# A change to a kernel

A Trainium2 kernel in raw Bass. Each change is traced through the code before it is run; then its result is given, and at the end why.

## The inputs

From the reference program:

~~~python
kernel_name = 'mk_seq_preln_d1_jaxref_r8_125019'
_drawn_inputs = setup_inputs
def setup_inputs(seed: int=0):
    np.random.seed(seed)
    _w = jnp.asarray
    def _L0_attn_setup():
        import jax, jax.numpy as jnp
        import numpy as np
        B, S, HID = (1, 256, 512)
        NH, NKV = (32, 8)
        HD = HID // NH
        GROUPS = NH // NKV
        ROPE_THETA = 10000.0
        def _rope_cos_sin(seq_len, head_dim, dtype=jnp.float32):
            inv_freq = 1.0 / ROPE_THETA ** (jnp.arange(0, head_dim, 2, dtype=jnp.float32) / head_dim)
            t = jnp.arange(seq_len, dtype=jnp.float32)
            freqs = jnp.outer(t, inv_freq)
            emb = jnp.concatenate([freqs, freqs], axis=-1)
            return (jnp.cos(emb).astype(dtype), jnp.sin(emb).astype(dtype))
        def _rotate_half(x):
            x1, x2 = jnp.split(x, 2, axis=-1)
            return jnp.concatenate([-x2, x1], axis=-1)
        def _apply_rope(x, cos, sin):
            return x * cos[None, None] + _rotate_half(x) * sin[None, None]
        key = jax.random.key(seed)
        k1, k2, k3, k4, k5 = jax.random.split(key, 5)
        return {'hidden_states': jax.random.normal(k1, (B, S, HID), jnp.float32), 'Wq': jax.random.normal(k2, (NH * HD, HID), jnp.float32) * 0.02, 'Wk': jax.random.normal(k3, (NKV * HD, HID), jnp.float32) * 0.02, 'Wv': jax.random.normal(k4, (NKV * HD, HID), jnp.float32) * 0.02, 'Wo': jax.random.normal(k5, (HID, NH * HD), jnp.float32) * 0.02}
    _L0_attn_in = _L0_attn_setup()
    def _L0_ffn_setup():
        import jax, jax.numpy as jnp
        import numpy as np
        HIDDEN = 512
        INTER = 1376
        key = jax.random.key(seed)
        k0, k1, k2, k3 = jax.random.split(key, 4)
        scale_h = 1.0 / np.sqrt(HIDDEN)
        scale_i = 1.0 / np.sqrt(INTER)
        return {'x': jax.random.normal(k0, (4, 32, HIDDEN), dtype=jnp.float32), 'w_gate': jax.random.normal(k1, (INTER, HIDDEN), dtype=jnp.float32) * scale_h, 'w_up': jax.random.normal(k2, (INTER, HIDDEN), dtype=jnp.float32) * scale_h, 'w_down': jax.random.normal(k3, (HIDDEN, INTER), dtype=jnp.float32) * scale_i}
    _L0_ffn_in = _L0_ffn_setup()
    _d = {'L0_attn_hidden_states': _L0_attn_in['hidden_states'], 'L0_attn_Wq': _L0_attn_in['Wq'], 'L0_attn_Wk': _L0_attn_in['Wk'], 'L0_attn_Wv': _L0_attn_in['Wv'], 'L0_attn_Wo': _L0_attn_in['Wo'], 'L0_ffn_w_gate': _L0_ffn_in['w_gate'], 'L0_ffn_w_up': _L0_ffn_in['w_up'], 'L0_ffn_w_down': _L0_ffn_in['w_down']}
    _x0 = _d['L0_attn_hidden_states']
    _d['L0_attn_hidden_states'] = jax.random.normal(jax.random.fold_in(jax.random.key(seed), 1), (2, 1024, 512), dtype=_x0.dtype)
    del _x0
    return _d
def setup_inputs(seed=0):
    import zlib
    import numpy as np
    out = dict(_drawn_inputs(seed))
    spreads = {}
    factors = {'L0_attn_Wq': 8.0, 'L0_attn_Wk': 8.0, 'L0_attn_Wv': 2.691, 'L0_attn_Wo': 2.788}
    for name, (base, spread) in spreads.items():
        noise = np.random.default_rng([zlib.crc32(name.encode()), seed]).standard_normal(out[name].shape)
        drawn = base * np.exp(spread * noise) if base else spread * noise
        out[name] = jnp.asarray(drawn.astype(out[name].dtype))
    for name, factor in factors.items():
        out[name] = (out[name] * factor).astype(out[name].dtype)
    return out
~~~

## The kernel

This version passes the check below. Parts that the changes do not touch are left out, as marked.

~~~python
from contextlib import ExitStack
import concourse.bass as bass
from concourse import mybir
ALU = mybir.AluOpType
ACT = mybir.ActivationFunctionType
F32 = mybir.dt.float32
F32R = mybir.dt.float32r
BF16 = mybir.dt.bfloat16
P = 128
HID = 512
KT = HID // P
BATCH, SEQ = 2, 1024
TOK = BATCH * SEQ
TT = TOK // P
ST = SEQ // P
NH, NKV = 32, 8
HD = HID // NH
GH = NH // NKV
QROWS, KROWS = NH * HD, NKV * HD
QK = QROWS + KROWS
QKV = QK + KROWS
QKT = QK // P
NG = BATCH * NKV
PARTS = 3
STACK = 6 * HD
STACKM = STACK + PARTS
INTER = 1376
IT = -(-INTER // P)
CT = 4
CW = CT * P
EPS = 1e-5
SCALE = HD ** -0.5
NEG = -3.0e38
def wait(engine, sem, value):
    if not (isinstance(value, int) and value <= 0):
        engine.wait_ge(sem, value)
def wait_apart(engine, sem, value, passed):
    if not (isinstance(value, int) and value <= 0):
        engine.wait_ge(sem, value)
        if not isinstance(value, int):
            engine.sem_inc(passed, 1)
def identity(engine, sem, tensor, n):
    engine.memset(tensor[:, :], 0.0).then_inc(sem, 1)
    engine.wait_ge(sem, n + 1)
    engine.affine_select(out=tensor[:, :], in_=tensor[:, :], compare_op=ALU.not_equal, fill=1.0, base=0,
                         pattern=[[-1, P]], channel_multiplier=1).then_inc(sem, 1)
def over_tiles(engine, step):
    for t in range(-2, 4):
        step(t, t % 2)
    with engine.Fori(2, TT // 2 - 1) as pair:
        step(2 * pair, 0)
        step(2 * pair + 1, 1)
    for t in range(TT - 2, TT + 2):
        step(t, t % 2)
def exists(t):
    return not isinstance(t, int) or 0 <= t < TT
# ... lines 57 to 61 left out
    def sb(self, name, shape, dt):
        return self.ctx.enter_context(self.nc.sbuf_tensor(name, shape, dt))
    def sem(self, name):
        return self.ctx.enter_context(self.nc.semaphore(name))
class ForB(Between):
    SLOTS = 3
    LOADS = PARTS * (PARTS + 1) + 1
    def __init__(self, nc, ctx):
        super().__init__(nc, ctx)
        self.v_all = self.sb("v_all", [P, NG, ST, 2 * HD], F32)
# ... lines 72 to 80 stand in the diff
        for m in range(PARTS):
            for r in range(PARTS - m):
                sp.dma_start(self.q_stack[slot][rows:rows + HD, :, :],
                             q_parts[m, bass.ds(n * GH * HD, GH * HD), :].rearrange("(h d) t -> d h t", d=HD)
                             ).then_inc(done, 16)
                sp.dma_start(self.k_stack[slot][rows:rows + HD, :], k_parts[r, bass.ds(n * HD, HD), :]).then_inc(done, 16)
                rows += HD
# ... lines 88 to 103 stand in the diff
        self.up_hi = self.sb("up_hi", [P, 2 * KT, INTER], F32R)
        self.up_lo = self.sb("up_lo", [P, 2 * KT, INTER], F32R)
        self.xn_raw = self.sb("ffn_xn_raw", [P, KT, CW], F32)
        self.xn_hi = self.sb("ffn_xn_hi", [P, 2, KT, CW], F32R)
        self.xn_lo = self.sb("ffn_xn_lo", [P, 2, KT, CW], F32R)
def phase_a(nc, x, wqkv_t, cos_t, sin_t, q_parts, k_parts, for_b):
    v_all, parts, parts_out = for_b.v_all, for_b.parts, for_b.parts_out
    with ExitStack() as ctx:
        def sb(name, shape, dt):
            return ctx.enter_context(nc.sbuf_tensor(name, shape, dt))
        def ps(name, shape):
# ... lines 115 to 121 stand in the diff
        sin = sb("a_sin", [P, TT, HD], F32)
        ident = sb("a_ident", [P, P], F32)
        x_in = sb("a_x_in", [P, 2, HID], F32)
# ... lines 125 to 128 left out
        eps = sb("a_eps", [P, 1], F32)
        xn = sb("a_xn", [P, 2, HID], F32)
        xn_hi = sb("a_xn_hi", [P, 2, HID], F32R)
        xn_lo = sb("a_xn_lo", [P, 2, HID], F32R)
# ... lines 133 to 135 left out
        rest = sb("a_rest", [P, 2, QK], F32)
# ... lines 137 to 147 stand in the diff
        var_done = sem("a_var_done")
# ... lines 149 to 152 left out
        xn_hi_done = sem("a_xn_hi_done")
        passed = sem("a_passed")
        xn_lo_done = sem("a_xn_lo_done")
# ... lines 156 to 166 left out
        def tok(t):
            return bass.ds(t * P, P)
        def store(engine, b):
            for done in (part0_done, part1_done, part2_done):
                engine.wait_ge(done, ST * (b + 1))
            for m in range(PARTS):
# ... lines 173 to 175 left out
                engine.dma_start(k_parts[m, b * KROWS:(b + 1) * KROWS, :],
                                 parts[:, m, QROWS // P, at]).then_inc(parts_out[b], 16)
        @block.sync
# ... lines 179 to 185 stand in the diff
            def load(t, s):
                sp.wait_ge(xn_done, t - 1)
                sp.dma_start(x_in[:, s, :], x[tok(t), :]).then_inc(x_loaded[s], 16)
# ... lines 189 to 196 left out
            sp.wait_ge(ones_set, 1)
            sp.wait_ge(v_done, ST)
# ... lines 199 to 202 left out
        def _(pool):
# ... lines 204 to 209 stand in the diff
                wait(pool, rt_done, t - 1)
                pool.tensor_tensor(roped[:, s, :], by_cos[:, s, :], by_sin[:, s, :], ALU.add).then_inc(roped_done, 1)
            def last_part(t, s):
                pool.wait_ge(part1_done, t + 1)
                pool.tensor_tensor(parts[:, 2, :, tok(t)], rest[:, s, :].rearrange("p (c t) -> p c t", c=QKT),
                                   parts[:, 1, :, tok(t)], ALU.subtract).then_inc(part2_done, 1)
            def step(t, s):
                if exists(t - 2):
                    last_part(t - 2, s)
                if exists(t):
                    add(t, s)
            over_tiles(pool, step)
        @block.scalar
        def _(act):
# ... lines 224 to 243 left out
            def second_part(t, s):
                act.wait_ge(rest_done, t + 1)
                act.activation(parts[:, 1, :, tok(t)], rest[:, s, :].rearrange("p (c t) -> p c t", c=QKT),
                               ACT.Copy).then_inc(part1_done, 1)
            def step(t, s):
                if exists(t + 1):
                    hi(t + 1, 1 - s)
                if exists(t - 2):
                    first_parts(t - 2, s)
# ... lines 253 to 261 stand in the diff
                    values(t - 1, 1 - s)
            act.wait_ge(pool_const, 3)
            act.wait_ge(ones_set, 1)
            over_tiles(act, step)
        @block.vector
        def _(dve):
# ... lines 268 to 310 left out
            def step(t, s):
                if exists(t + 2):
                    first_moments(t + 2, s)
                if exists(t + 1):
                    lo(t + 1, 1 - s)
                if exists(t + 2):
                    moments(t + 2, s)
                if exists(t - 2):
                    remainder(t - 2, s)
                if exists(t + 2):
                    normalise(t + 2, s)
# ... lines 322 to 328 stand in the diff
                    rotate(t, s)
            over_tiles(dve, step)
        @block.tensor
        def _(pe):
            def x_transposes(t, s):
                pe.wait_ge(xn_done, t + 1)
                wait(pe, xn_lo_done, t - 1)
                for k in range(KT):
                    mm = pe.transpose(xt_ps[:, s, k * P:(k + 1) * P], xn[:, s, k * P:(k + 1) * P], ident[:, :])
                mm.then_inc(xt_done, 1)
            def products(t, s):
# ... lines 340 to 344 left out
                for c0, c1 in ((0, QROWS), (QROWS, QKV)):
                    n = 0
                    for k in range(KT):
                        for a, w in ((xn_hi, w_hi), (xn_hi, w_lo), (xn_lo, w_hi)):
                            mm = pe.matmul(qkv_ps[:, s, c0:c1], a[:, s, k * P:(k + 1) * P], w[:, k, c0:c1],
# ... lines 350 to 352 left out
            def r_transposes(t, s):
                pe.wait_ge(roped_done, t + 1)
                wait(pe, rest_done, t)
                for c in range(QKT):
                    mm = pe.transpose(rt_ps[:, c * P:(c + 1) * P], roped[:, s, c * P:(c + 1) * P], ident[:, :])
                mm.then_inc(rt_done, 1)
            def step(t, s):
                if exists(t + 1):
                    x_transposes(t + 1, 1 - s)
                if exists(t - 2):
                    r_transposes(t - 2, s)
                if exists(t):
                    if isinstance(t, int) and t == 0:
                        pe.wait_ge(w_lo_ready, KT)
# ... lines 367 to 373 stand in the diff
    SLOTS, LOADS = for_b.SLOTS, for_b.LOADS
    HALF = SEQ // 2
    CHUNKS = [(hf, j) for hf in range(2) for j in range((hf + 1) * ST // 2)]
    NC = len(CHUNKS)
# ... lines 378 to 383 stand in the diff
            self.n, self.slot, self.turn = SLOTS * p + k, k % SLOTS, p + k // SLOTS
        def next(self, by=1):
            return At(self.p, self.k + by)
        def has(self, by=1):
            return not isinstance(self.n, int) or self.n + by < NG
    def start_of(c):
        hf, j = CHUNKS[c]
# ... lines 391 to 428 left out
    with ExitStack() as ctx:
        def sb(name, shape, dt):
            return ctx.enter_context(nc.sbuf_tensor(name, shape, dt))
        def ps(name, shape, dt=F32):
            return ctx.enter_context(nc.psum_tensor(name, shape, dt))
# ... lines 434 to 445 stand in the diff
        neg_max = sb("b_neg_max", [P, PARTS, UNITS], BF16)
        neg_max_t = sb("b_neg_max_t", [PARTS * UNITS, P], BF16)
        o_sb = sb("b_o_sb", [P, 2, HALF], F32)
        max_ps = ps("b_max_ps", [P, 2 * SEQ])
# ... lines 450 to 458 stand in the diff
        turned = sem("b_turned")
        turn_copied = sem("b_turn_copied")
        neg_in = sem("b_neg_in")
        scores_exp = sem("b_scores_exp")
# ... lines 463 to 468 stand in the diff
        dve_passed = sem("b_dve_passed")
        pool_passed = sem("b_pool_passed")
        o_stored = [sem(f"b_o_stored{s}") for s in range(2)]
# ... lines 472 to 474 left out
        def _(sp):
            def neg_rows(g):
                sp.wait_ge(turn_copied, g.n + 1)
                for m in range(PARTS):
                    sp.dma_start(q_stack[g.slot][STACK + m:STACK + m + 1, :, :].rearrange("m h (i t) -> m (h i) t", t=P),
# ... lines 480 to 488 stand in the diff
                    for_b.load(sp, g2.n, g2.slot, q_parts, k_parts)
                if not (isinstance(g.n, int) and g.n == 0):
                    store(g.next(-1), 1)
                store(g, 0)
                if g.has(1):
                    neg_rows(g.next(1))
# ... lines 495 to 521 stand in the diff
                pool.wait_ge(max_read, UNITS * (g.n + 1))
                wait_apart(pool, turned, g.n, pool_passed)
                pool.tensor_scalar(ng[:, 0, :], mx, -1.0, None, ALU.mult).then_inc(neg_done, 1)
                wait_apart(pool, neg_done, base + 1, pool_passed)
                pool.tensor_tensor(rs[:, 0, :], mx, ng[:, 0, :], ALU.add).then_inc(neg_done, 1)
                wait_apart(pool, neg_done, base + 2, pool_passed)
                pool.tensor_scalar(ng[:, 1, :], rs[:, 0, :], -1.0, None, ALU.mult).then_inc(neg_done, 1)
# ... lines 529 to 535 left out
            def step(g):
                if g.has(1):
                    split(g.next(1))
            over_groups(pool, step)
        @block.scalar
        def _(act):
            def copy_turn(g):
                act.wait_ge(turned, g.n + 1)
                wait(act, neg_in, 16 * PARTS * g.n)
# ... lines 545 to 551 stand in the diff
                    q0, w = start_of(c)
                    for h in range(GH):
                        i = c * GH + h
                        act.wait_ge(scores_exp, GH * NC * g.n + i + 1)
# ... lines 556 to 566 left out
            over_groups(act, step)
# ... lines 568 to 574 stand in the diff
                b0 = HALF * banks_of(u)[0]
                dve.wait_ge(scores_max, UNITS * g.n + u + 1)
                wait_apart(dve, max_read, UNITS * g.n + u - 3, dve_passed)
                dve.tensor_tensor_reduce(masked[:, u % 4, 0:w], max_ps[:, b0:b0 + w], mask[:, SEQ - w:], 1.0, NEG,
                                         ALU.add, ALU.max, maxima[:, g.slot, h * ST + i:h * ST + i + 1]).then_inc(max_read, 1)
            for u in range(UNITS):
                unit(At(0, 0), u)
# ... lines 582 to 587 stand in the diff
                            unit(g.next(by), u)
            over_groups(dve, step)
        @block.tensor
        def _(pe):
# ... lines 592 to 624 left out
            def times_values(g, c):
# ... lines 626 to 631 left out
                for h in range(GH):
                    mm = pe.matmul(o_ps[h * 2 * HD:(h + 1) * 2 * HD, o0:o0 + w], v_here[g.slot][:, j, :],
# ... lines 634 to 636 left out
            def step(g):
                for c in range(NC):
                    for h in range(GH):
                        exp_scores(g, c, h)
                        for kind, by, u in PLAN[c * GH + h]:
                            if kind == "u" and g.has(by):
                                max_scores(g.next(by), u)
                            if kind == "t" and g.has(by):
                                turn(g.next(by), g.next(by + 1) if g.has(by + 1) else None)
                    if c >= 2:
# ... lines 647 to 655 stand in the diff
                max_scores(At(0, 1), u)
# ... lines 657 to 662 left out
def split_weights(pool, pieces, loaded, hi_ready, lo_ready):
    def load(k):
        wait(pool, lo_ready, k - 1)
        pool.dma_start(pieces[k][1], pieces[k][0]).then_inc(loaded[k % 2], 16)
    load(0)
    for k, (_, raw, hi, lo) in enumerate(pieces):
        if k + 1 < len(pieces):
            load(k + 1)
        pool.wait_ge(loaded[k % 2], 16 * (k // 2 + 1))
# ... lines 672 to 678 stand in the diff
            return ctx.enter_context(nc.sbuf_tensor(name, shape, dt))
        def ps(name, shape):
# ... lines 681 to 695 stand in the diff
        std = sb("c_std", [P, 2, 1], F32)
# ... lines 697 to 714 stand in the diff
        x1_done = sem("c_x1_done")
# ... lines 716 to 721 left out
        xt_copied = sem("c_xt_copied")
        xn_loaded = sem("c_xn_loaded")
# ... lines 724 to 750 stand in the diff
                sp.wait_ge(xt_stored[s], 8 * TT)
        @block.gpsimd
# ... lines 753 to 777 stand in the diff
                act.activation(std[:, s, :], mean_var[:, s, 1:2], ACT.Sqrt, bias=eps[:, :]).then_inc(std_done, 1)
            def out(t, s):
                act.wait_ge(xt_done, t + 1)
                if isinstance(t, int):
# ... lines 782 to 788 stand in the diff
            def store_xt(t, s):
                act.wait_ge(xt_copied, t + 1)
                act.dma_start(xn_t[:, tok(t)].rearrange("(k p) t -> p k t", p=P),
                              xt_sb[:, s, :].rearrange("p (k t) -> p k t", k=KT)).then_inc(xt_stored[s], 16)
            def step(t, s):
                if exists(t + 1):
                    hi(t + 1, 1 - s)
                if exists(t - 2):
                    out(t - 2, s)
                if exists(t - 1):
                    std_of(t - 1, 1 - s)
# ... lines 800 to 822 stand in the diff
                dve.wait_ge(x_loaded[s], twice(s, t))
                if isinstance(t, int):
                    wait(dve, x1_stored[s], 16 * (t // 2))
# ... lines 826 to 832 stand in the diff
                dve.bn_stats(stats[:, s, :], x1_sb[:, s, :]).then_inc(stats_done, 1)
# ... lines 834 to 836 left out
            def normalise(t, s):
                dve.wait_ge(std_done, t + 1)
                dve.reciprocal(rstd[:, s, :], std[:, s, :]).then_inc(rstd_done, 1)
                dve.wait_ge(rstd_done, t + 1)
                wait(dve, xt_done, t - 1)
                dve.tensor_scalar(xn[:, s, :], x1_sb[:, s, :], mean_var[:, s, 0:1], rstd[:, s, :],
                                  ALU.subtract, ALU.mult).then_inc(xn_done, 1)
# ... lines 844 to 897 stand in the diff
                    products(t, s)
            pe.wait_ge(pool_const, 2)
            over_tiles(pe, step)
def phase_d(nc, wd_t, x1, xn_t, out, for_d, from_c):
    NCH = TT // CT
    SPLIT_AT = 4
    def rows(i):
        return min(P, INTER - i * P)
    with ExitStack() as ctx:
        def sb(name, shape, dt):
            return ctx.enter_context(nc.sbuf_tensor(name, shape, dt))
        def ps(name, shape):
            return ctx.enter_context(nc.psum_tensor(name, shape, F32))
        def sem(name):
            return ctx.enter_context(nc.semaphore(name))
# ... lines 913 to 920 stand in the diff
        prod = sb("d_prod", [P, CW], F32)
        g_ps = ps("d_g_ps", [P, 2, CW])
        u_ps = ps("d_u_ps", [P, 2, CW])
        y_ps = ps("d_y_ps", [P, CT, HID])
# ... lines 925 to 929 left out
        xn_hi_done = sem("d_xn_hi_done")
        xn_lo_done = sem("d_xn_lo_done")
# ... lines 932 to 1048 left out
        def _(pe):
# ... lines 1050 to 1060 left out
            def down(c, i):
# ... lines 1062 to 1067 left out
                for a in range(CT):
                    toks = slice(a * P, (a + 1) * P)
                    for n, (h, w) in enumerate(((h_hi, wd_hi), (h_hi, wd_lo), (h_lo, wd_hi))):
                        mm = pe.matmul(y_ps[:, a, :], h[0:r, i % 2, toks], w[0:r, i, :],
# ... lines 1072 to 1083 left out
            down(NCH - 1, IT - 1)
# ... lines 1085 to 1091 stand in the diff
        for_c = ForC(nc, until_d)
# ... lines 1093 to 1101 stand in the diff
    import numpy as np
# ... lines 1103 to 1126 left out
~~~

## The check

Each version is built for the chip and then run in the instruction-level simulator with its race detector on. The run must end, and the outputs must be finite and agree with the reference within bounds. A version can fail by a data race, a semaphore race, a deadlock, NaN or inf, wrong values, a read of memory that it has not written, or a refusal by the build. The simulator fills memory that was never written with NaN and refuses most reads of bytes that still belong to an earlier tile. The race detector takes semaphore waits and drains, with what follows from them, as order. Queue order serves between TensorE's matmuls and transposes, except in the row-tile case below; on another engine it does not order a compute instruction's write after an earlier compute instruction's read, whatever the distance. It also counts as data races, when nothing orders them, two engines on one PSUM bank and 32-partition quadrant, reads included; two matmuls from different row tiles of one tiling mode into one bank and quadrant; and two Pool instructions in which different Q7 cores both read or both write the same 16 partitions, the cores being counted from each operand's start partition. A wait on an engine's compute instruction covers its earlier compute instructions. Most reads of SBUF or PSUM bytes last written under another tensor's name are refused, padding included.

## Change 1, to the kernel above

~~~diff
--- before.py
+++ after.py
@@ -72,9 +72,25 @@
         self.parts = self.sb("parts", [P, PARTS, QKT, TOK], BF16)
         self.q_stack = [self.sb(f"q_stack{s}", [P, GH, SEQ], BF16) for s in range(self.SLOTS)]
         self.k_stack = [self.sb(f"k_stack{s}", [P, SEQ], BF16) for s in range(self.SLOTS)]
+        self.mask = self.sb("mask", [P, SEQ], BF16)
+        self.future = self.sb("future", [P, P], BF16)
+        self.ident = self.sb("ident", [P, P], BF16)
         self.v_here = [self.sb(f"v_here{s}", [P, ST, 2 * HD], F32) for s in range(self.SLOTS)]
         self.parts_out = [self.sem(f"parts_out{b}") for b in range(BATCH)]
         self.stack_in = [self.sem(f"stack_in{s}") for s in range(self.SLOTS)]
+    def constants(self, pool, ones_set, mask_set, ident_set):
+        for s in range(self.SLOTS):
+            pool.memset(self.k_stack[s][STACK:STACKM, :], 1.0).then_inc(ones_set, 1)
+            pool.wait_ge(ones_set, s + 1)
+        pool.memset(self.mask[:, :], 0.0).then_inc(mask_set, 1)
+        pool.wait_ge(mask_set, 1)
+        pool.affine_select(out=self.mask[:, SEQ - P:], in_=self.mask[:, SEQ - P:], compare_op=ALU.is_ge, fill=NEG,
+                           base=0, pattern=[[-1, P]], channel_multiplier=1).then_inc(mask_set, 1)
+        pool.memset(self.future[:, :], 0.0).then_inc(mask_set, 1)
+        pool.wait_ge(mask_set, 3)
+        pool.affine_select(out=self.future[:, :], in_=self.future[:, :], compare_op=ALU.is_ge, fill=NEG, base=0,
+                           pattern=[[1, P]], channel_multiplier=-1).then_inc(mask_set, 1)
+        identity(pool, ident_set, self.ident, 0)
     def load(self, sp, n, slot, q_parts, k_parts):
         done = self.stack_in[slot]
         rows = 0
@@ -88,16 +104,29 @@
         sp.dma_start(self.v_here[slot][:, :, :], self.v_all[:, bass.ds(n, 1), :, :].rearrange("p a j d -> p (a j) d")
                      ).then_inc(done, 16)
 class ForC(Between):
+    CHUNKS = 4
+    CHUNK = SEQ // CHUNKS
     def __init__(self, nc, ctx):
         super().__init__(nc, ctx)
         self.w_hi = self.sb("wo_hi", [P, KT, HID], F32R)
         self.w_lo = self.sb("wo_lo", [P, KT, HID], F32R)
-        self.o_in = self.sb("o_in", [P, 2, NKV, P], F32)
+        self.o_in = self.sb("o_in", [P, 2, KT, P], F32)
+        self.r_in = self.sb("r_in", [P, 2, KT, P], F32)
         self.o_loaded = [self.sem(f"o_loaded{s}") for s in range(2)]
-    def load(self, sp, o_rows, t, s):
-        sp.dma_start(self.o_in[:, s, :, :],
-                     o_rows[bass.ds(t // ST * NKV, NKV), :, bass.ds(t % ST * P, P)].rearrange("g p t -> p g t")
-                     ).then_inc(self.o_loaded[s], 16)
+    def load(self, sp, o_vals, recips, t, s):
+        for dst, src in ((self.o_in, o_vals), (self.r_in, recips)):
+            rows = src.rearrange("g r t -> (g r) t")[bass.ds(t // ST * HID, HID), bass.ds(t % ST * P, P)]
+            sp.dma_start(dst[:, s, :, :], rows.rearrange("(k p) t -> p k t", p=P)).then_inc(self.o_loaded[s], 16)
+    def load_sums(self, sp, o_sums, b, sums, loaded):
+        o_sums = o_sums.rearrange("g h t -> (g h) t")
+        for c in range(self.CHUNKS):
+            sp.dma_start(sums[c * NH:(c + 1) * NH, :], o_sums[b * NH:(b + 1) * NH, c * self.CHUNK:(c + 1) * self.CHUNK]
+                         ).then_inc(loaded, 16)
+    def store_recips(self, sp, recips, b, inverted, stored):
+        rows = recips[b * NKV:(b + 1) * NKV, :, :].rearrange("g (h d) t -> (g h) d t", d=HD)
+        for c in range(self.CHUNKS):
+            sp.dma_start(rows[:, :, c * self.CHUNK:(c + 1) * self.CHUNK],
+                         inverted[c * NH:(c + 1) * NH, :].unsqueeze(1).to_broadcast([NH, HD, self.CHUNK])).then_inc(stored, 16)
 class ForD(Between):
     def __init__(self, nc, ctx):
         super().__init__(nc, ctx)
@@ -115,7 +144,7 @@
             return ctx.enter_context(nc.psum_tensor(name, shape, F32))
         def sem(name):
             return ctx.enter_context(nc.semaphore(name))
-        w_raw = sb("a_w_raw", [P, KT, QKV], F32)
+        w_raw = sb("a_w_raw", [P, 2, QKV], F32)
         w_hi = sb("a_w_hi", [P, KT, QKV], F32R)
         w_lo = sb("a_w_lo", [P, KT, QKV], F32R)
         cos = sb("a_cos", [P, TT, HD], F32)
@@ -137,11 +166,14 @@
         xt_ps = ps("a_xt_ps", [P, 2, HID])
         qkv_ps = ps("a_qkv_ps", [P, 2, 1024])
         rt_ps = ps("a_rt_ps", [P, 1024])
-        weights_in = sem("a_weights_in")
+        weights_in = [sem(f"a_weights_in{s}") for s in range(2)]
         tables_in = sem("a_tables_in")
         x_loaded = [sem(f"a_x_loaded{s}") for s in range(2)]
         pool_const = sem("a_pool_const")
         ones_set = sem("a_ones_set")
+        stack_ones_set = sem("a_stack_ones_set")
+        mask_set = sem("a_mask_set")
+        ident_set = sem("a_ident_set")
         w_hi_ready = sem("a_w_hi_ready")
         w_lo_ready = sem("a_w_lo_ready")
         stats_done = sem("a_stats_done")
@@ -179,7 +211,9 @@
         def _(sp):
             sp.dma_start(x_in[:, 0, :], x[0:P, :]).then_inc(x_loaded[0], 16)
             sp.dma_start(x_in[:, 1, :], x[P:2 * P, :]).then_inc(x_loaded[1], 16)
-            sp.dma_start(w_raw[:, :, :], wqkv_t.rearrange("(k p) n -> p k n", p=P)).then_inc(weights_in, 16)
+            for k in range(KT):
+                wait(sp, w_lo_ready, k - 1)
+                sp.dma_start(w_raw[:, k % 2, :], wqkv_t[k * P:(k + 1) * P, :]).then_inc(weights_in[k % 2], 16)
             for b in range(BATCH):
                 sp.dma_start(cos[:, b * ST:(b + 1) * ST, :], cos_t.rearrange("(t p) d -> p t d", p=P)).then_inc(tables_in, 16)
                 sp.dma_start(sin[:, b * ST:(b + 1) * ST, :], sin_t.rearrange("(t p) d -> p t d", p=P)).then_inc(tables_in, 16)
@@ -204,6 +238,7 @@
             identity(pool, pool_const, ident, 0)
             pool.memset(eps[:, :], EPS).then_inc(pool_const, 1)
             pool.memset(v_all[:, :, :, :], 1.0).then_inc(ones_set, 1)
+            for_b.constants(pool, stack_ones_set, mask_set, ident_set)
             def add(t, s):
                 pool.wait_ge(cos_done, t + 1)
                 pool.wait_ge(sin_done, 2 * t + 2)
@@ -253,9 +288,9 @@
                 if exists(t + 2):
                     std_of(t + 2, s)
                 if isinstance(t, int) and t == -2:
-                    act.wait_ge(weights_in, 16)
                     for k in range(KT):
-                        act.activation(w_hi[:, k, :], w_raw[:, k, :], ACT.Copy).then_inc(w_hi_ready, 1)
+                        act.wait_ge(weights_in[k % 2], 16 * (k // 2 + 1))
+                        act.activation(w_hi[:, k, :], w_raw[:, k % 2, :], ACT.Copy).then_inc(w_hi_ready, 1)
                 if exists(t - 2):
                     second_part(t - 2, s)
                 if exists(t - 1):
@@ -322,7 +357,7 @@
                 if isinstance(t, int) and t == -2:
                     for k in range(KT):
                         dve.wait_ge(w_hi_ready, k + 1)
-                        dve.tensor_tensor(w_lo[:, k, :], w_raw[:, k, :], w_hi[:, k, :].bitcast(F32),
+                        dve.tensor_tensor(w_lo[:, k, :], w_raw[:, k % 2, :], w_hi[:, k, :].bitcast(F32),
                                           ALU.subtract).then_inc(w_lo_ready, 1)
                     dve.wait_ge(tables_in, 64)
                 if exists(t):
@@ -367,7 +402,7 @@
                     products(t, s)
             pe.wait_ge(pool_const, 2)
             over_tiles(pe, step)
-def phase_b(nc, q_parts, k_parts, for_b, o_rows, wo_t, for_c):
+def phase_b(nc, q_parts, k_parts, for_b, wo_t, for_c, o_vals, o_sums, recips):
     UNITS = GH * ST
     AHEAD = 6
     TURN = 2
@@ -378,6 +413,7 @@
     DIAG = [c for c, (hf, j) in enumerate(CHUNKS) if j * P >= hf * HALF]
     PRING = 4
     ERING = 3
+    STORES = GH + 1
     class At:
         def __init__(self, p, k):
             self.p, self.k = p, k
@@ -434,12 +470,12 @@
         def sem(name):
             return ctx.enter_context(nc.semaphore(name))
         q_stack, k_stack, v_here = for_b.q_stack, for_b.k_stack, for_b.v_here
+        mask, future, ident = for_b.mask, for_b.future, for_b.ident
         stack_in = for_b.stack_in
+        sums = sb("b_sums", [P, for_c.CHUNK], F32)
+        inverted = sb("b_inverted", [P, for_c.CHUNK], F32)
         wo_raw = sb("b_wo_raw", [P, 2, HID], F32)
         probs = sb("b_probs", [P, PRING, GH, HALF], F32)
-        mask = sb("b_mask", [P, SEQ], BF16)
-        future = sb("b_future", [P, P], BF16)
-        ident = sb("b_ident", [P, P], BF16)
         masked = sb("b_masked", [P, 4, SEQ], BF16)
         maxima = sb("b_maxima", [P, SLOTS, UNITS], F32)
         max_rest = sb("b_max_rest", [P, 2, UNITS], F32)
@@ -450,9 +486,6 @@
         exp_ps = ps("b_exp_ps", [P, ERING, HALF])
         o_ps = ps("b_o_ps", [P, HALF])
         turn_ps = max_ps[0:PARTS * UNITS, 0:P // 2].bitcast(BF16)
-        ones_set = sem("b_ones_set")
-        mask_set = sem("b_mask_set")
-        ident_set = sem("b_ident_set")
         scores_max = sem("b_scores_max")
         max_read = sem("b_max_read")
         neg_done = sem("b_neg_done")
@@ -463,6 +496,9 @@
         exp_done = sem("b_exp_done")
         pv_done = sem("b_pv_done")
         o_copied = sem("b_o_copied")
+        sums_in = sem("b_sums_in")
+        inverted_done = sem("b_inverted_done")
+        recips_out = sem("b_recips_out")
         wo_loaded = [sem(f"b_wo_loaded{s}") for s in range(2)]
         wo_hi_ready = sem("b_wo_hi_ready")
         wo_lo_ready = sem("b_wo_lo_ready")
@@ -480,9 +516,20 @@
                                  neg_max_t[m * UNITS:(m + 1) * UNITS, :]).then_inc(neg_in, 16)
             def store(g, hf):
                 sp.wait_ge(o_copied, 2 * g.n + hf + 1)
-                sp.dma_start(o_rows[bass.ds(g.n, 1), :, hf * HALF:(hf + 1) * HALF].rearrange("a p t -> (a p) t"),
-                             o_sb[:, hf, :]).then_inc(o_stored[hf], 16)
+                cols = slice(hf * HALF, (hf + 1) * HALF)
+                for h in range(GH):
+                    sp.dma_start(o_vals[bass.ds(g.n, 1), h * HD:(h + 1) * HD, cols].rearrange("a p t -> (a p) t"),
+                                 o_sb[h * 2 * HD:(h * 2 + 1) * HD, hf, :]
+                                 ).then_inc(o_stored[hf], 16)
+                sp.dma_start(o_sums[bass.ds(g.n, 1), :, cols].rearrange("a h t -> (a h) t"), o_sb[HD:P:2 * HD, hf, :]).then_inc(o_stored[hf], 16)
             def step(g):
+                if isinstance(g.n, int) and g.n == NG - 3:
+                    sp.wait_ge(o_stored[0], 16 * STORES * g.n)
+                    sp.wait_ge(o_stored[1], 16 * STORES * (g.n - 1))
+                    for_c.load_sums(sp, o_sums, 0, sums, sums_in)
+                if isinstance(g.n, int) and g.n == NG - 1:
+                    sp.wait_ge(inverted_done, 1)
+                    for_c.store_recips(sp, recips, 0, inverted, recips_out)
                 if g.has(2):
                     wait(sp, pv_done, NC * g.n)
                     g2 = g.next(2)
@@ -495,27 +542,14 @@
             neg_rows(At(0, 0))
             sp.wait_ge(for_b.parts_out[1], 16 * 2 * PARTS)
             over_groups(sp, step)
-            for hf in range(2):
-                sp.wait_ge(o_stored[hf], 16 * (NG - 1))
+            sp.wait_ge(recips_out, 16 * for_c.CHUNKS)
             for t in range(2):
-                for_c.load(sp, o_rows, t, t)
+                for_c.load(sp, o_vals, recips, t, t)
             store(At(0, NG - 1), 1)
-            sp.wait_ge(o_stored[0], 16 * NG)
-            sp.wait_ge(o_stored[1], 16 * NG)
+            sp.wait_ge(o_stored[0], 16 * STORES * NG)
+            sp.wait_ge(o_stored[1], 16 * STORES * NG)
         @block.gpsimd
         def _(pool):
-            for s in range(SLOTS):
-                pool.memset(k_stack[s][STACK:STACKM, :], 1.0).then_inc(ones_set, 1)
-            pool.wait_ge(ones_set, SLOTS)
-            pool.memset(mask[:, :], 0.0).then_inc(mask_set, 1)
-            pool.wait_ge(mask_set, 1)
-            pool.affine_select(out=mask[:, SEQ - P:], in_=mask[:, SEQ - P:], compare_op=ALU.is_ge, fill=NEG, base=0,
-                               pattern=[[-1, P]], channel_multiplier=1).then_inc(mask_set, 1)
-            pool.memset(future[:, :], 0.0).then_inc(mask_set, 1)
-            pool.wait_ge(mask_set, 3)
-            pool.affine_select(out=future[:, :], in_=future[:, :], compare_op=ALU.is_ge, fill=NEG, base=0,
-                               pattern=[[1, P]], channel_multiplier=-1).then_inc(mask_set, 1)
-            identity(pool, ident_set, ident, 0)
             def split(g):
                 mx, rs, ng = maxima[:, g.slot, :], max_rest, neg_max
                 base = SPLIT * g.n
@@ -545,7 +579,7 @@
                 act.activation(neg_max_t[:, :], turn_ps, ACT.Copy).then_inc(turn_copied, 1)
             def copy_o(g, hf):
                 act.wait_ge(pv_done, NC * g.n + (NC if hf else ST // 2))
-                wait(act, o_stored[hf], 16 * g.n)
+                wait(act, o_stored[hf], 16 * STORES * g.n)
                 act.activation(o_sb[:, hf, :], o_ps[:, :], ACT.Copy).then_inc(o_copied, 1)
             def step(g):
                 for c in range(NC):
@@ -568,7 +602,6 @@
             copy_o(At(0, NG - 1), 1)
         @block.vector
         def _(dve):
-            dve.wait_ge(mask_set, 2)
             def unit(g, u):
                 i, h = unit_of(u)
                 w = P * (i + 1)
@@ -582,6 +615,9 @@
             for u in range(AHEAD):
                 unit(At(0, 1), u)
             def step(g):
+                if isinstance(g.n, int) and g.n == NG - 2:
+                    dve.wait_ge(sums_in, 16 * for_c.CHUNKS)
+                    dve.reciprocal(inverted[:, :], sums[:, :]).then_inc(inverted_done, 1)
                 for here in PLAN:
                     for kind, by, u in here:
                         if kind == "u" and g.has(by):
@@ -647,9 +683,6 @@
                         times_values(g, c - 2)
                     elif not (isinstance(g.n, int) and g.n == 0):
                         times_values(g.next(-1), NC + c - 2)
-            pe.wait_ge(ones_set, SLOTS)
-            pe.wait_ge(mask_set, 4)
-            pe.wait_ge(ident_set, 2)
             for u in range(UNITS):
                 max_scores(At(0, 0), u)
             for u in range(TURN):
@@ -672,7 +705,7 @@
         pool.tensor_copy(hi, raw).then_inc(hi_ready, 1)
         pool.wait_ge(hi_ready, k + 1)
         pool.tensor_tensor(lo, raw, hi.bitcast(F32), ALU.subtract).then_inc(lo_ready, 1)
-def phase_c(nc, x, o_rows, x1, xn_t, wgu_t, for_c, for_d):
+def phase_c(nc, x, o_vals, o_sums, recips, x1, xn_t, wgu_t, for_c, for_d):
     XRING = 4
     with ExitStack() as ctx:
         def sb(name, shape, dt):
@@ -681,15 +714,17 @@
             return ctx.enter_context(nc.psum_tensor(name, shape, F32))
         def sem(name):
             return ctx.enter_context(nc.semaphore(name))
-        w_hi, w_lo, o_in, o_loaded = for_c.w_hi, for_c.w_lo, for_c.o_in, for_c.o_loaded
+        w_hi, w_lo, o_in, r_in, o_loaded = for_c.w_hi, for_c.w_lo, for_c.o_in, for_c.r_in, for_c.o_loaded
+        up_hi, up_lo = for_d.up_hi, for_d.up_lo
         ident = sb("c_ident", [P, P], F32)
+        eps = sb("c_eps", [P, 1], F32)
+        sums = sb("c_sums", [P, for_c.CHUNK], F32)
+        inverted = sb("c_inverted", [P, for_c.CHUNK], F32)
         up_raw = sb("c_up_raw", [P, 2, INTER], F32)
-        eps = sb("c_eps", [P, 1], F32)
         x_in = sb("c_x_in", [P, XRING, HID], F32)
-        rsum = sb("c_rsum", [P, 2, NH], F32)
-        attn = sb("c_attn", [P, 2, HID], F32)
-        attn_hi = sb("c_attn_hi", [P, 2, HID], F32R)
-        attn_lo = sb("c_attn_lo", [P, 2, HID], F32R)
+        attn = sb("c_attn", [P, 2, KT, P], F32)
+        attn_hi = sb("c_attn_hi", [P, 2, KT, P], F32R)
+        attn_lo = sb("c_attn_lo", [P, 2, KT, P], F32R)
         x1_sb = sb("c_x1_sb", [P, 2, HID], F32)
         stats = sb("c_stats", [P, 2, 6], F32)
         mean_var = sb("c_mean_var", [P, 2, 2], F32)
@@ -697,18 +732,19 @@
         rstd = sb("c_rstd", [P, 2, 1], F32)
         xn = sb("c_xn", [P, 2, HID], F32)
         xt_sb = sb("c_xt_sb", [P, 2, HID], F32)
-        ot_ps = ps("c_ot_ps", [P, 2, 1024])
-        at_ps = ps("c_at_ps", [P, HID])
         y_ps = ps("c_y_ps", [P, 2, HID])
-        xt_ps = ps("c_xt_ps", [P, HID])
+        xt_ps = ps("c_xt_ps", [P, 2, HID])
         x_loaded = [sem(f"c_x_loaded{s}") for s in range(2)]
         x1_stored = [sem(f"c_x1_stored{s}") for s in range(2)]
         xt_stored = [sem(f"c_xt_stored{s}") for s in range(2)]
         pool_const = sem("c_pool_const")
-        ot_done = sem("c_ot_done")
-        rsum_done = sem("c_rsum_done")
+        sums_in = sem("c_sums_in")
+        inverted_done = sem("c_inverted_done")
+        recips_out = sem("c_recips_out")
+        up_loaded = sem("c_up_loaded")
+        up_hi_ready = sem("c_up_hi_ready")
+        up_lo_ready = sem("c_up_lo_ready")
         attn_done = sem("c_attn_done")
-        at_done = sem("c_at_done")
         attn_hi_done = sem("c_attn_hi_done")
         attn_lo_done = sem("c_attn_lo_done")
         y_done = sem("c_y_done")
@@ -724,27 +760,48 @@
         xn_hi_done = sem("c_xn_hi_done")
         xn_lo_done = sem("c_xn_lo_done")
         passed = sem("c_passed")
-        up_loaded = [sem(f"c_up_loaded{s}") for s in range(2)]
-        up_hi_ready = sem("c_up_hi_ready")
-        up_lo_ready = sem("c_up_lo_ready")
+        sp_passed = sem("c_sp_passed")
         block = ctx.enter_context(nc.Block())
         def tok(t):
             return bass.ds(t * P, P)
         def twice(s, t):
             return 16 * (t // 2 + 1) if isinstance(t, int) else 8 * (t - s) + 16
+        def is_last(t, by=0):
+            return isinstance(t, int) and t == TT - 1 + by
+        def piece(t):
+            return t // 2
+        def flat(tensor, i):
+            return tensor[:, bass.ds(i, 1), :].rearrange("p a n -> p (a n)")
         @block.sync
         def _(sp):
             def load_o(t, s):
-                wait(sp, ot_done, t - 1)
-                for_c.load(sp, o_rows, t, s)
+                wait(sp, attn_done, t - 1)
+                for_c.load(sp, o_vals, recips, t, s)
             def load_x(t, s):
                 wait(sp, x1_done, t - XRING + 1)
-                sp.dma_start(x_in[:, bass.ds(t % XRING, 1), :].rearrange("p a n -> p (a n)"), x[tok(t), :]).then_inc(x_loaded[s], 16)
+                sp.dma_start(flat(x_in, t % XRING), x[tok(t), :]).then_inc(x_loaded[s], 16)
+            def load_piece(t):
+                q = piece(t)
+                wait_apart(sp, up_lo_ready, t - 2, sp_passed)
+                wait_apart(sp, up_loaded, 8 * t, sp_passed)
+                sp.dma_start(flat(up_raw, q % 2), wgu_t[bass.ds(q * P, P), :]).then_inc(up_loaded, 16)
             def step(t, s):
                 if exists(t + 2):
                     if not isinstance(t, int) or t >= 0:
                         load_o(t + 2, s)
                     load_x(t + 2, s)
+                    if s == 0:
+                        load_piece(t + 2)
+                if isinstance(t, int) and t == -2:
+                    for_c.load_sums(sp, o_sums, 1, sums, sums_in)
+                if isinstance(t, int) and t == 3:
+                    sp.wait_ge(inverted_done, 1)
+                    for_c.store_recips(sp, recips, 1, inverted, recips_out)
+                    sp.wait_ge(recips_out, 16 * for_c.CHUNKS)
+                if is_last(t):
+                    for r in range(2):
+                        sp.wait_ge(xt_stored[r], 8 * CT)
+                    sp.dma_start(for_d.xn_raw[:, :, :], xn_t[:, 0:CW].rearrange("(k p) t -> p k t", p=P)).then_inc(xn_loaded, 16)
             over_tiles(sp, step)
             for s in range(2):
                 sp.wait_ge(x1_stored[s], 8 * TT)
@@ -753,25 +810,33 @@
         def _(pool):
             identity(pool, pool_const, ident, 0)
             pool.memset(eps[:, :], EPS).then_inc(pool_const, 1)
-            up_hi, up_lo = for_d.up_hi, for_d.up_lo
-            split_weights(pool, [(wgu_t[k * P:(k + 1) * P, :], up_raw[:, k % 2, :], up_hi[:, k, :], up_lo[:, k, :])
-                                 for k in range(2 * KT)], up_loaded, up_hi_ready, up_lo_ready)
-            for s in range(2):
-                pool.wait_ge(xt_stored[s], 8 * CT)
-            pool.dma_start(for_d.xn_raw[:, :, :], xn_t[:, 0:CW].rearrange("(k p) t -> p k t", p=P)).then_inc(xn_loaded, 16)
-            pool.wait_ge(xn_loaded, 16)
-            for k in range(KT):
-                pool.tensor_copy(for_d.xn_hi[:, 0, k, :], for_d.xn_raw[:, k, :]).then_inc(xn_hi_done, 1)
-                pool.wait_ge(xn_hi_done, k + 1)
-                pool.tensor_tensor(for_d.xn_lo[:, 0, k, :], for_d.xn_raw[:, k, :], for_d.xn_hi[:, 0, k, :].bitcast(F32),
-                                   ALU.subtract).then_inc(xn_lo_done, 1)
+            def normalise_sums(t, s):
+                pool.wait_ge(o_loaded[s], 2 * twice(s, t))
+                wait(pool, attn_hi_done, t - 1)
+                wait(pool, attn_lo_done, t - 1)
+                pool.tensor_tensor(attn[:, s, :, :], o_in[:, s, :, :], r_in[:, s, :, :], ALU.mult).then_inc(attn_done, 1)
+            def piece_lo(t):
+                q = piece(t)
+                pool.wait_ge(up_hi_ready, t + 2)
+                pool.tensor_tensor(flat(up_lo, q), flat(up_raw, q % 2), flat(up_hi, q).bitcast(F32),
+                                   ALU.subtract).then_inc(up_lo_ready, 2)
+            def step(t, s):
+                if exists(t + 2):
+                    normalise_sums(t + 2, s)
+                if s == 1 and exists(t - 1):
+                    piece_lo(t - 1)
+            over_tiles(pool, step)
         @block.scalar
         def _(act):
             act.wait_ge(pool_const, 3)
             def hi(t, s):
-                act.wait_ge(at_done, t + 1)
+                act.wait_ge(attn_done, t + 1)
                 wait(act, y_done, t - 1)
-                act.activation(attn_hi[:, s, :], at_ps[:, :], ACT.Copy).then_inc(attn_hi_done, 1)
+                act.activation(attn_hi[:, s, :, :], attn[:, s, :, :], ACT.Copy).then_inc(attn_hi_done, 1)
+            def piece_hi(t):
+                q = piece(t)
+                act.wait_ge(up_loaded, 8 * t + 16)
+                act.activation(flat(up_hi, q), flat(up_raw, q % 2), ACT.Copy).then_inc(up_hi_ready, 2)
             def std_of(t, s):
                 act.wait_ge(var_done, t + 1)
                 wait(act, rstd_done, t - 1)
@@ -782,7 +847,7 @@
                     wait(act, xt_stored[s], 16 * (t // 2))
                 else:
                     act.wait_ge(xt_stored[s], 8 * (t - s))
-                act.activation(xt_sb[:, s, :], xt_ps[:, :], ACT.Copy).then_inc(xt_copied, 1)
+                act.activation(xt_sb[:, s, :], xt_ps[:, s, :], ACT.Copy).then_inc(xt_copied, 1)
             def store_x1(t, s):
                 act.wait_ge(x1_done, t + 1)
                 act.dma_start(x1[tok(t), :], x1_sb[:, s, :]).then_inc(x1_stored[s], 16)
@@ -800,23 +865,19 @@
                     store_x1(t - 1, 1 - s)
                 if exists(t - 2):
                     store_xt(t - 2, s)
+                if s == 0 and exists(t):
+                    piece_hi(t)
+                if is_last(t, 1):
+                    act.wait_ge(xn_loaded, 16)
+                    for k in range(KT):
+                        act.activation(for_d.xn_hi[:, 0, k, :], for_d.xn_raw[:, k, :], ACT.Copy).then_inc(xn_hi_done, 1)
             over_tiles(act, step)
         @block.vector
         def _(dve):
-            def invert_sums(t, s):
-                dve.wait_ge(ot_done, t + 1)
-                wait(dve, at_done, t - 1)
-                wait(dve, attn_done, t - 1)
-                rows = ot_ps[:, s, :].rearrange("p (h r) -> p h r", r=2 * HD)
-                dve.reciprocal(rsum[:, s, :].unsqueeze(2), rows[:, :, HD:HD + 1]).then_inc(rsum_done, 1)
-            def divide(t, s):
-                rows = ot_ps[:, s, :].rearrange("p (h r) -> p h r", r=2 * HD)
-                dve.wait_ge(rsum_done, t + 1)
-                dve.tensor_tensor(attn[:, s, :].rearrange("p (h d) -> p h d", d=HD), rows[:, :, 0:HD],
-                                  rsum[:, s, :].unsqueeze(2).to_broadcast([P, NH, HD]), ALU.mult).then_inc(attn_done, 1)
             def lo(t, s):
                 dve.wait_ge(attn_hi_done, t + 1)
-                dve.tensor_tensor(attn_lo[:, s, :], at_ps[:, :], attn_hi[:, s, :].bitcast(F32),
+                wait(dve, y_done, t - 1)
+                dve.tensor_tensor(attn_lo[:, s, :, :], attn[:, s, :, :], attn_hi[:, s, :, :].bitcast(F32),
                                   ALU.subtract).then_inc(attn_lo_done, 1)
             def residual(t, s):
                 dve.wait_ge(y_done, t + 1)
@@ -826,7 +887,7 @@
                 else:
                     dve.wait_ge(x1_stored[s], 8 * (t - s))
                 wait(dve, xn_done, t - 1)
-                dve.tensor_tensor(x1_sb[:, s, :], y_ps[:, s, :], x_in[:, bass.ds(t % XRING, 1), :].rearrange("p a n -> p (a n)"), ALU.add).then_inc(x1_done, 1)
+                dve.tensor_tensor(x1_sb[:, s, :], y_ps[:, s, :], flat(x_in, t % XRING), ALU.add).then_inc(x1_done, 1)
             def first_moments(t, s):
                 dve.wait_ge(x1_done, t + 1)
                 wait(dve, std_done, t - 1)
@@ -844,54 +905,38 @@
             def step(t, s):
                 if exists(t - 1):
                     residual(t - 1, 1 - s)
-                if exists(t + 2):
-                    invert_sums(t + 2, s)
-                if exists(t - 1):
                     first_moments(t - 1, 1 - s)
-                if exists(t + 2):
-                    divide(t + 2, s)
-                if exists(t - 1):
                     moments(t - 1, 1 - s)
                 if exists(t + 1):
                     lo(t + 1, 1 - s)
                 if exists(t - 1):
                     normalise(t - 1, 1 - s)
+                if isinstance(t, int) and t == 0:
+                    dve.wait_ge(sums_in, 16 * for_c.CHUNKS)
+                    dve.reciprocal(inverted[:, :], sums[:, :]).then_inc(inverted_done, 1)
             over_tiles(dve, step)
+            for k in range(KT):
+                dve.wait_ge(xn_hi_done, k + 1)
+                dve.tensor_tensor(for_d.xn_lo[:, 0, k, :], for_d.xn_raw[:, k, :], for_d.xn_hi[:, 0, k, :].bitcast(F32),
+                                  ALU.subtract).then_inc(xn_lo_done, 1)
         @block.tensor
         def _(pe):
-            def o_transposes(t, s):
-                pe.wait_ge(o_loaded[s], twice(s, t))
-                wait(pe, attn_done, t - 1)
-                for g in range(NKV):
-                    mm = pe.transpose(ot_ps[:, s, g * P:(g + 1) * P], o_in[:, s, g, :], ident[:, :])
-                mm.then_inc(ot_done, 1)
-            def a_transposes(t, s):
-                pe.wait_ge(attn_done, t + 1)
-                wait(pe, attn_lo_done, t)
-                for k in range(KT):
-                    mm = pe.transpose(at_ps[:, k * P:(k + 1) * P], attn[:, s, k * P:(k + 1) * P], ident[:, :])
-                mm.then_inc(at_done, 1)
             def products(t, s):
                 pe.wait_ge(attn_lo_done, t + 1)
                 wait(pe, x1_done, t - 1)
                 n = 0
                 for k in range(KT):
                     for a, w in ((attn_hi, w_hi), (attn_hi, w_lo), (attn_lo, w_hi)):
-                        mm = pe.matmul(y_ps[:, s, :], a[:, s, k * P:(k + 1) * P], w[:, k, :],
-                                       start=(n == 0), stop=(n == 3 * KT - 1))
+                        mm = pe.matmul(y_ps[:, s, :], a[:, s, k, :], w[:, k, :], start=(n == 0), stop=(n == 3 * KT - 1))
                         n += 1
                 mm.then_inc(y_done, 1)
             def x_transposes(t, s):
                 pe.wait_ge(xn_done, t + 1)
-                wait(pe, xt_copied, t)
+                wait(pe, xt_copied, t - 1)
                 for k in range(KT):
-                    mm = pe.transpose(xt_ps[:, k * P:(k + 1) * P], xn[:, s, k * P:(k + 1) * P], ident[:, :])
+                    mm = pe.transpose(xt_ps[:, s, k * P:(k + 1) * P], xn[:, s, k * P:(k + 1) * P], ident[:, :])
                 mm.then_inc(xt_done, 1)
             def step(t, s):
-                if exists(t + 2):
-                    o_transposes(t + 2, s)
-                if exists(t + 1):
-                    a_transposes(t + 1, 1 - s)
                 if exists(t - 2):
                     x_transposes(t - 2, s)
                 if exists(t):
@@ -913,8 +958,8 @@
         up_hi, up_lo = for_d.up_hi, for_d.up_lo
         xn_raw, xn_hi, xn_lo = for_d.xn_raw, for_d.xn_hi, for_d.xn_lo
         h_hi, h_lo = from_c.w_hi, from_c.w_lo
-        gate = from_c.o_in[:, :, 0:CT, :].rearrange("p s a t -> p s (a t)")
-        wd_raw = from_c.o_in[:, :, CT:2 * CT, :].rearrange("p s a t -> p s (a t)")
+        gate = from_c.o_in[:, :, :, :].rearrange("p s a t -> p s (a t)")
+        wd_raw = from_c.r_in[:, :, :, :].rearrange("p s a t -> p s (a t)")
         wd_hi = sb("d_wd_hi", [P, IT, HID], F32R)
         wd_lo = sb("d_wd_lo", [P, IT, HID], F32R)
         y_sb = sb("d_y_sb", [P, CT, HID], F32)
@@ -1085,7 +1130,9 @@
 def transformer_layer(nc, x, wqkv_t, wo_t, wgu_t, wd_t, cos_t, sin_t, out):
     q_parts = nc.dram_tensor("q_parts", [PARTS, BATCH * QROWS, SEQ], BF16, kind="Internal").ap()
     k_parts = nc.dram_tensor("k_parts", [PARTS, BATCH * KROWS, SEQ], BF16, kind="Internal").ap()
-    o_rows = nc.dram_tensor("o_rows", [NG, P, SEQ], F32, kind="Internal").ap()
+    o_vals = nc.dram_tensor("o_vals", [NG, GH * HD, SEQ], F32, kind="Internal").ap()
+    o_sums = nc.dram_tensor("o_sums", [NG, GH, SEQ], F32, kind="Internal").ap()
+    recips = nc.dram_tensor("recips", [NG, GH * HD, SEQ], F32, kind="Internal").ap()
     x1 = nc.dram_tensor("x1", [TOK, HID], F32, kind="Internal").ap()
     xn_t = nc.dram_tensor("xn_t", [HID, TOK], F32, kind="Internal").ap()
     with ExitStack() as until_d:
@@ -1093,9 +1140,9 @@
         with ExitStack() as until_b:
             for_b = ForB(nc, until_b)
             phase_a(nc, x, wqkv_t, cos_t, sin_t, q_parts, k_parts, for_b)
-            phase_b(nc, q_parts, k_parts, for_b, o_rows, wo_t, for_c)
+            phase_b(nc, q_parts, k_parts, for_b, wo_t, for_c, o_vals, o_sums, recips)
         for_d = ForD(nc, until_d)
-        phase_c(nc, x, o_rows, x1, xn_t, wgu_t, for_c, for_d)
+        phase_c(nc, x, o_vals, o_sums, recips, x1, xn_t, wgu_t, for_c, for_d)
         phase_d(nc, wd_t, x1, xn_t, out, for_d, for_c)
 def kernel(L0_attn_hidden_states, L0_attn_Wq, L0_attn_Wk, L0_attn_Wv, L0_attn_Wo, L0_ffn_w_gate, L0_ffn_w_up,
            L0_ffn_w_down):
~~~

### Trace

1. Hunks in order.
- ForB: new SBUF `mask`, `future`, `ident`; `constants` takes over the Pool setup of phase B.
- ForC: `o_in`, `r_in` [P,2,KT,P]; `load` issues two DMAs on `o_loaded[s]`; new `load_sums`, `store_recips`.
- Phase A: `w_raw` has two slots, `weights_in[0..1]`; SP loads per k behind `w_lo_ready`; Pool calls `constants`; ACT and DVE read `w_raw[:, k % 2, :]`.
- Phase B: `STORES = 5`; `sums`, `inverted`; `store` writes `o_vals` and `o_sums`; sums load at g = 13, reciprocal at 14, `recips` store at 15; constants and their waits removed.
- Phase C: o and a transposes removed; Pool computes `attn`; the up-weight split goes to SP, ACT, Pool on one `up_loaded`; `xt_ps` has two slots; batch-1 `recips`; the first `xn` split moves.
- Phase D: `gate` on `o_in`, `wd_raw` on `r_in`.
- Top level: DRAM `o_vals`, `o_sums`, `recips`.

2. Phase A weights. k = 0, 1 load with no wait. k = 2 waits `w_lo_ready >= 1`: DVE's k = 0 subtract has finished, and it had waited `w_hi_ready >= 1`, so both readers of slot 0 are done. k = 3 waits 2. ACT waits `weights_in[k % 2]` at 16, 16, 32, 32, one DMA in flight per semaphore. Cycle? DVE reaches `w_lo` in step -2 after `normalise(0)`, needing only x tile 0, loaded first. The table loads follow k = 3, and DVE waits `tables_in` after `w_lo`. No cycle.

3. `constants`. Each `k_stack` memset is followed by `pool.wait_ge(ones_set, s + 1)`; mask and future waits match the removed code. The first `k_stack` memset follows `pool.memset(v_all...)` with no wait. `v_all` starts at partition 0, so core k writes 16k..16k+15; the memset starts at partition 96 with 3 partitions. Counted from each start partition, core 0 writes 96..98 while core 6 writes 96..111 of `v_all`. The rule names different cores on the same 16 partitions. Does it apply across different tensors? The added per-memset waits do not separate these two. In the removed code the three memsets ran unwaited among themselves, all with the same core mapping, and were followed by `pool.wait_ge(ones_set, SLOTS)` before the 128-partition `mask` memset. That wait had no data purpose (`mask` and `k_stack` share no bytes), which indicates the rule bites on partitions, not bytes. In the new code nothing waits on phase A's `ones_set` on Pool between `pool.memset(v_all[:, :, :, :], 1.0).then_inc(ones_set, 1)` and `pool.memset(self.k_stack[0][STACK:STACKM, :], 1.0)`. The `eps` memset before it is unwaited too. The Trainium skill, GPSIMD Engine Reference, states that consecutive Pool instructions are not a barrier between Q7 cores, so queue order does not close it. Both instructions write partitions 96..111's block from different cores (6 and 0), unordered: a data race by the check's wording, at the start of phase A.

4. Early `for_b.load` in phase A writes `k_stack` rows 0..95; the memset writes 96..98. Disjoint bytes. The removed waits of phase B (`mask_set`, `ones_set`, `ident_set`) are replaced by the block boundary, on which `v_all` and `w_hi` already depend; its mechanism is not printed.

5. Phase B stores. Each `store` adds 5 × 16 = 80. `copy_o(g, hf)` waits `80 * g.n`, all stores of groups below g; the store of g needs `o_copied` after that, so no later increments fill the count. `o_sb[HD:P:2 * HD, hf, :]` picks partitions 16, 48, 80, 112 by a dim-0 step on a DMA; the Trainium skill, DMA: Bandwidth & Descriptors, forbids partition steps only in later dims, and does not say whether the builder accepts a stepped dim 0.

6. Sums at g = 13. SP waits `o_stored[0] >= 80*13`: step 12 issued `store(12, 0)`, 13 stores, full count. `o_stored[1] >= 80*12`: stores 0..11 issued, full count. Batch 0 is groups 0..7, covered. The `isinstance` tests need groups 13..15 unrolled statically; `over_groups` is left out. DVE reciprocal at step 14 waits 64. DVE step 14 handles units of groups 15 and beyond; SP step 13 needs ACT progress in step 13 only, no cycle. SP step 15 waits `inverted_done`, stores with a broadcast source (zero step in a middle dim, last dim 256 contiguous). Destination elements are named once.

7. After the loop: `recips_out >= 64`, then tiles 0, 1 read `o_vals` of batch 0, whose stores SP waited in step 6 of this trace. Row order (g, h, d) gives 512 rows per batch, matching `Wo` rows.

8. Phase C loads. `normalise_sums(t)` waits `o_loaded[s] >= 2*twice`: tile 0: 32, tile 2: 64, loop t: 16(t-s)+32; for t = 6, 128 = four loads × 32. `load_o(t)` waits `attn_done >= t-1`, tile t-2 read. Batch-1 tile 8 loads in step 6, after `recips_out` waited in step 3. DVE reciprocal at step 0 needs `sums_in`, issued at step -2 after `load_piece(0)`. Fine.

9. Pieces. `load_piece(t)` for t = 0, 2, .., 14: q = 0..7. Waits `up_loaded >= 8t` = 16q, all earlier pieces, so one DMA in flight. `up_lo_ready >= t-2` = 2(q-1): piece q-2 lo done, freeing the slot; its hi preceded. `piece_hi(t)` waits 16q+16; but SP may issue piece q+1 as soon as 16(q+1) is reached, while ACT's wait at 16(q+1) was already met by a complete count, so the wait is exact. `piece_lo(t-1)` at odd steps, t-1 = 0..14, waits `up_hi_ready >= 2q+2`. Cycle? SP step 2 loads piece 2 needing lo 0, Pool step 1, after `normalise_sums(3)`, whose load came in SP step 1. Consistent. In the loop `t // 2` and `q % 2` on a loop value resemble `t // ST`, `t % ST` already used.

10. `attn` slot reuse: Pool waits hi and lo of t-2. `attn_lo` waits `y_done >= t-1`. `xt_ps` slots are separate banks; PE waits `xt_copied >= t-1`. `xn_raw` load at step 15 waits `xt_stored >= 32` while later stores increment the same semaphore; the earlier Pool wait had the same exposure, and each slot's next store follows ACT's own wait on the previous one. ACT at step 16 copies, DVE subtracts after the loop.

11. Phase D views are [P,2,512] as before. SBUF: phase A saves 6 KiB, adds 2.5 KiB.

12. Weighing: the counts of phases A to C close. The unwaited pair of Pool memsets in step 3, `v_all` from partition 0 and `k_stack[0]` from partition 96, is present on every schedule and early in phase A. A build refusal of the stepped partition DMA is possible but not shown. The forecast is a data race.

Verdict before the run: it fails with a data race (chance of passing: 27 in 100).

### Result

The version failed with a data race.

~~~text
RaceCondition: Serialization hazard (Pool instruction with Q7 core 6 writing SBUF partitions 96-111 then Pool instruction with Q7 core 0 writing SBUF partitions 96-111): the earlier instruction is Pool instruction #9 and engine Pool is only synchronized with Pool instructions through #5 when the current instruction issues; two Q7 cores both reading, or both writing, the same 16 SBUF partitions at the same time can corrupt data and hang the Pool engine (seen on trn2 hardware). Make the Pool engine wait for the earlier instruction's completion before it issues the current one.
Earlier instruction:
I-152 :  PL Memset out=[dt.float32@v_all_set:[[4096, 128], [1, 4096]]] mode=Const constant=1065353216  update:S[a_ones_set]++1
Current instruction:
I-153 :  PL Memset out=[dt.bfloat16@k_stack0_set+98304:[[1024, 3], [1, 1024]]] mode=Const constant=16256  update:S[a_stack_ones_set]++1
~~~

## Trying a fix

Step 3 of the trace found this pair: Pool #9 (I-152) is the `v_all` memset, where core 6 writes 96-111; I-153 is the `k_stack0` memset, where core 0 writes them. Pool was synchronized only through #5. The missing wait is on `a_ones_set`.

~~~diff
--- before.py
+++ after.py
@@ -239,4 +239,5 @@
             pool.memset(eps[:, :], EPS).then_inc(pool_const, 1)
             pool.memset(v_all[:, :, :, :], 1.0).then_inc(ones_set, 1)
+            pool.wait_ge(ones_set, 1)
             for_b.constants(pool, stack_ones_set, mask_set, ident_set)
             def add(t, s):
~~~

The wait for `ones_set` at 1 covers the `v_all` memset and everything earlier on Pool. Each later `k_stack` memset is waited for, and the following Pool operands start at partition 0, so no second core pair shows. The awaited increment comes from an instruction ahead of the wait, so no cycle arises and no space is added. The remaining risk is a hidden fault in phase B or C, whose printed counts close. Chance of passing: 83 in 100.

The patched version passed the check.

The run confirms that one wait removes the reported pair and that no second fault shows in the check; the patched version was not run on a chip. The patch cures the fault: core 0 cannot start on the block while core 6 still fills it. It keeps the whole change and gives up only the overlap of the `v_all` memset with the start of `constants`.

## Why change 1 failed

The deciding rule comes from the check: cores are counted from each operand's start partition, and two of them must not write one 16-partition block unordered, whether or not the tensors share bytes. Before the change, the `k_stack` memsets opened phase B's Pool stream behind the block boundary, and `pool.wait_ge(ones_set, SLOTS)` stood before the `mask` memset. The reported corruption and hangs were seen on trn2 hardware.

The trace in hindsight. Step 3 decided it.

False: step 2, "needing only x tile 0"; ScalarE's `std_of` also stands behind `pool_const` 3 and `ones_set` 1. Step 6, "groups 15 and beyond"; `NG` = 16, so 15 is the last. Step 7, "matching `Wo` rows"; the 512 head indices are the columns of `Wo`, which has `HID` rows.

Resting on left-out lines: step 2 (phase A `normalise`), step 4 (that phase A calls `for_b.load`; the mechanism of the block boundary is not printed either), step 6 (`over_groups`, `PLAN`).

The trace named no second fault. The patched version keeps the stepped `o_sb[HD:P:2 * HD, hf, :]` DMA and the removal of the phase B waits, so build and simulator accept both.

To carry over. When Pool setup code is moved next to other Pool instructions, compare each operand's start partition with those of the earlier Pool instructions that no wait covers yet. If different Q7 cores, counted from each start, would both read or both write the same 16 partitions, even in different tensors, look for a wait or an explicit drain on Pool between the two that covers the earlier one; a wait on a later Pool compute instruction ahead of the second covers it too.
